# A change to a kernel

A Trainium2 kernel in raw Bass. Each change is traced through the code before it is run; then its result is given, and at the end why.

## The inputs

From the reference program:

~~~python
kernel_name = 'mk_perceiver_d2_seqx_r4_64f019'
~~~

The reference program's inputs, by name, type and shape:

~~~text
x: float32 [16, 64, 256]
ctx_1024: float32 [16, 256, 256]
mask_BxS2_ik0: int32 [16, 256]
L0_xattn_ln_l_w: float32 [256]
L0_xattn_ln_l_b: float32 [256]
L0_xattn_ln_c_w: float32 [256]
L0_xattn_ln_c_b: float32 [256]
L0_xattn_Wq: float32 [256, 1024]
L0_xattn_Wkv: float32 [256, 2048]
L0_xattn_Wo: float32 [1024, 256]
L0_xattn_bo: float32 [256]
L0_attn_wq: float32 [256, 64]
L0_attn_bq: float32 [64]
L0_attn_wqc: float32 [64, 128]
L0_attn_bqc: float32 [128]
L0_attn_wqr: float32 [256, 128]
L0_attn_bqr: float32 [128]
L0_attn_wkv: float32 [256, 64]
L0_attn_bkv: float32 [64]
L0_attn_wkr: float32 [256, 128]
L0_attn_bkr: float32 [128]
L0_attn_wkc: float32 [64, 128]
L0_attn_bkc: float32 [128]
L0_attn_wv: float32 [64, 256]
L0_attn_bv: float32 [256]
L0_attn_wo: float32 [256, 256]
L0_attn_bo: float32 [256]
L0_ffn_ln1_g: float32 [256]
L0_ffn_ln1_b: float32 [256]
L0_ffn_ln2_g: float32 [256]
L0_ffn_ln2_b: float32 [256]
L0_ffn_Wq: float32 [256, 256]
L0_ffn_Wk: float32 [256, 256]
L0_ffn_Wv: float32 [256, 256]
L0_ffn_Wo: float32 [256, 256]
L0_ffn_Wg: float32 [256, 8]
L0_ffn_W1: float32 [8, 256, 1024]
L0_ffn_b1: float32 [8, 1024]
L0_ffn_W2: float32 [8, 1024, 256]
L0_ffn_b2: float32 [8, 256]
L1_xattn_Wq: float32 [256, 256]
L1_xattn_bq: float32 [256]
L1_xattn_Wk: float32 [256, 256]
L1_xattn_bk: float32 [256]
L1_xattn_Wv: float32 [256, 256]
L1_xattn_bv: float32 [256]
L1_xattn_Wo: float32 [256, 256]
L1_xattn_bo: float32 [256]
L1_attn_W_Q: float32 [256, 256]
L1_attn_W_K: float32 [256, 256]
L1_attn_W_V: float32 [256, 256]
L1_attn_W_O: float32 [256, 256]
L1_ffn_k0: bool [512, 1024]
L1_ffn_k1: bool [1024, 1024]
L1_ffn_k2: bool [1024, 256]
L1_ffn_s0: float32 []
L1_ffn_s1: float32 []
L1_ffn_s2: float32 []
~~~

## The kernel

This version passes the check below. Parts that the changes do not touch are left out, as marked.

~~~python
from contextlib import ExitStack
import numpy as np
import concourse.bass as bass
from concourse import mybir
F32 = mybir.dt.float32
F32R = mybir.dt.float32r
BF16 = mybir.dt.bfloat16
U8 = mybir.dt.uint8
U32 = mybir.dt.uint32
I32 = mybir.dt.int32
ALU = mybir.AluOpType
ACT = mybir.ActivationFunctionType
AX_X = mybir.AxisListType.X
P = 128
B, N, D, S = 16, 64, 256, 256
T = B * N // P
KD = D // P
H = 16
INNER = 1024
E, F = 8, 1024
FT = F // P
# ... lines 22 to 25 left out
COLS = {}
# ... lines 27 to 31 left out
def build(nc, a, out, upto=9):
    with ExitStack() as ctx:
        at = [(nc.sbuf_base + 31) // 32 * 32]
        def sb(name, shape, dt=F32):
            size = int(np.prod(shape[1:])) * (1 if dt == U8 else 2 if dt == BF16 else 4)
            here = at[0]
            at[0] += (size + 31) // 32 * 32
            assert at[0] <= nc.sbuf_usable_end, (name, at[0])
            return nc.alloc_sbuf_tensor_at(name, shape, dt, offset=here)
        def sem(name):
            return ctx.enter_context(nc.semaphore(name))
        ps = ctx.enter_context(nc.psum_tensor("ps", [P, 8, 512], F32))
# ... lines 44 to 61 left out
        ln_ve = sb("ln_ve", [P, 5])
# ... lines 63 to 68 stand in the diff
        mark = at[0]
# ... lines 70 to 73 left out
            g["lat"] = sb(tag + "lat", [P, D])
# ... lines 75 to 84 left out
            g["rinv"] = sb(tag + "rinv", [P, 2, 4])
            g["nmax"] = sb(tag + "nmax", [P, 2, 4])
            return g
        X0 = cross_buffers("x0", 8, INNER)
# ... lines 89 to 94 left out
        hT = sb("hT", [P, KD, P])
        qT = sb("qT", [P, KD, P])
        kTs = sb("kTs", [P, KD, P])
        cqkvT = sb("cqkvT", [P, P])
# ... lines 99 to 103 left out
        vbd = [sb(f"vbd{i}", [P, 2, 8, 2, 16]) for i in range(2)]
# ... lines 105 to 109 left out
        ffw0 = sb("ffw0", [P, KD, F], F32R)
        ffw1 = sb("ffw1", [P, FT, F], F32R)
        ffw2 = sb("ffw2", [P, FT, D], F32R)
        ffraw = sb("ffraw", [P, 2, 2, F], U8)
# ... lines 114 to 133 left out
        X1 = cross_buffers("x1", KD, D, h1_at)
# ... lines 135 to 142 left out
        ld = {k: sem("ld_" + k) for k in ("x", "const", "x0w", "mla", "sq0", "sq1", "xw", "pad", "wg", "b2")}
# ... lines 144 to 146 left out
        setup = sem("setup")
# ... lines 148 to 154 stand in the diff
            with e.Fori(0, T // 2 - 1) as i:
                for s in range(2):
# ... lines 157 to 162 stand in the diff
                last = nc.vector.bn_stats(ln_st[:, i, :], src)
            last.then_inc(ln_stats, 1)
            dve.wait_ge(ln_stats, idx + 1)
            dve.sem_inc(dve_go, 1)
            for i in range(len(srcs)):
                last = nc.vector.bn_aggr(ln_mv[:, i, :], ln_st[:, i, :])
            last.then_inc(ln_aggr, 1)
        def ln_rstd_pool(pool, k, idx):
            pool.wait_ge(ln_aggr, idx + 1)
            nc.gpsimd.tensor_tensor(ln_ve[:, 0:k], ln_mv[:, 0:k, 1], eps[:, 0:k], ALU.add).then_inc(ln_eps, 1)
            pool.wait_ge(ln_eps, idx + 1)
            nc.gpsimd.tensor_tensor(ln_rs[:, 0:k], ln_ve[:, 0:k], neghalf[:, 0:k], ALU.pow).then_inc(ln_rstd, 1)
        def ln_apply(dve, srcs, dsts, idx):
            dve.wait_ge(ln_rstd, idx + 1)
# ... lines 177 to 182 stand in the diff
                fill_done0 = sem(f"x{l}_fill_done0")
# ... lines 184 to 201 left out
                y_done = sem(f"x{l}_y_done")
# ... lines 203 to 209 stand in the diff
            c.first = {k: c.fills.index(k) for k in ("cT", "lat", "k", "v", "q")}
            c.kg = 8 if l == 0 else KD
            c.fill_done, c.fill_free = (c.fill_done0, c.fill_done1), (c.fill_free0, c.fill_free1)
# ... lines 213 to 220 stand in the diff
                kind, i, bank, m = c.fills[j], j - c.first[c.fills[j]], j % 2, c.per * t + j // 2
# ... lines 222 to 231 stand in the diff
                    for tok in range(4):
                        last = nc.tensor.transpose(dst[:, tok * P:tok * P + P], src[:, tok, i * P:i * P + P], ident)
                elif kind == "lat":
                    last = nc.tensor.transpose(dst[:, 0:P], g["lat"][:, i * P:i * P + P], ident)
# ... lines 236 to 278 left out
            def pad2(t, b):
                one = padneg[:, bass.ds(2 * t + b, 1), :]
# ... lines 281 to 290 left out
            def values(t, s, un):
# ... lines 292 to 297 left out
                for j in range(4):
                    p = 4 * hf + j
                    for kt in range(2):
                        if l == 0:
                            dst, w = ps[:, XV, j * P:j * P + P], g["v"][s][:, 2 * b + kt, p * P:p * P + P]
                        else:
                            dst, w = ps[32 * j:32 * j + 32, XV, 0:P], g["v"][s][:, 2 * b + kt, p * 32:p * 32 + 32]
                        last = nc.tensor.matmul(dst, w, g["pT"][un % 2][:, 2 * j + kt, :], start=(kt == 0), stop=(kt == 1))
                last.then_inc(c.pv_done, 1)
            def project(t):
                pe.wait_ge(c.y_free, t + 1)
                pe.wait_ge(c.pv_free, 4 * t + 5)
                for k in range(c.kg):
                    last = nc.tensor.matmul(ps[:, XY, 0:D], g["attT"][:, k, :], g["wo"][:, k, :], start=(k == 0), stop=(k == c.kg - 1))
                last.then_inc(c.y_done, 1)
# ... lines 313 to 331 left out
        def evacuate(eng, c, t, s, j):
            g, l = c.g, c.l
            kind, i, bank, m = c.fills[j], j - c.first[c.fills[j]], j % 2, c.per * t + j // 2
            src = ps[:, XF[bank], :]
# ... lines 336 to 365 left out
        def act_cross(act, c):
            g, l = c.g, c.l
            def exps(t, un):
                n, slot = 4 * t + un, un % 2
                act.wait_ge(c.clip_done, n + 1)
                for j in range(4):
# ... lines 372 to 374 left out
                    else:
                        if j == 0:
                            act.wait_ge(c.p_free, n + 1)
                        last = nc.scalar.activation(g["p"][slot][:, j, :], ps[:, XS + j // 2, (j % 2) * S:(j % 2) * S + S], ACT.Exp,
                                                    bias=g["nmax"][:, slot, j:j + 1], scale=0.25, accum_out=g["sum"][:, slot, j:j + 1])
# ... lines 380 to 391 left out
            def step(t, s, nxt):
# ... lines 393 to 403 left out
                    move_pT(t, un)
# ... lines 405 to 411 stand in the diff
                    srcs = [g["cin"][:, s, k, :] for k in range(4)] + [xt]
# ... lines 413 to 429 stand in the diff
                        for bank in range(2):
                            dve.wait_ge(c.fill_free[bank], c.per * t + c.first["k"] // 2 + 1)
# ... lines 432 to 458 left out
            def pick(t, un):
# ... lines 460 to 467 left out
                else:
                    nc.vector.tensor_scalar(g["pv0"][:, :], ps[:, XV, 0:N], par_of[:, 0:1], vec("xbv", hf), ALU.mult, ALU.add).then_inc(c.pv0_done, 1)
# ... lines 470 to 481 stand in the diff
                for s in range(2):
# ... lines 483 to 496 left out
            def step(t, s, nxt, more):
                for un in range(4):
# ... lines 499 to 514 left out
                    if more and un < 3:
                        if un == 1:
# ... lines 517 to 536 stand in the diff
                nc.gpsimd.tensor_tensor(g["p"][slot][:, :, :], g["p"][slot][:, :, :],
                                        g["rinv"][:, slot, :].rearrange("p (j o) -> p j o", o=1).broadcast_to((P, 4, S)),
                                        ALU.mult).then_inc(c.norm_done, 1)
# ... lines 540 to 544 left out
            with pool.Fori(0, T // 2 - 1) as i:
                for s in range(2):
                    t = 2 * i + s
                    scale_p(t, 1)
                    norm(t + 2, 0)
                    scale_p(t, 2)
# ... lines 551 to 560 stand in the diff
            lat_ps = sem("sa_lat_ps")
            lat = sem("sa_lat")
# ... lines 563 to 565 left out
            rope = sem("sa_rope")
# ... lines 567 to 573 stand in the diff
            max = sem("sa_max")
# ... lines 575 to 577 left out
            rinv = sem("sa_rinv")
            norm = sem("sa_norm")
# ... lines 580 to 584 left out
            y_free = sem("sa_y_free")
# ... lines 586 to 602 stand in the diff
                    last.then_inc(SA.lat_ps, 1)
# ... lines 604 to 608 left out
                    pe.wait_ge(SA.lat, g + 1)
# ... lines 610 to 634 stand in the diff
                pe.wait_ge(SA.kbd, g + 1)
# ... lines 636 to 643 left out
            def probs_T(t):
                g = g0 + t
                pe.wait_ge(SA.norm, g + 1)
                for j in range(8):
                    last = nc.tensor.transpose(ps[:, 5 + j // 4, (j % 4) * P:(j % 4) * P + P],
                                               pr[:, 2 * j:2 * j + 2, :].rearrange("p h n -> p (h n)"), ident)
                last.then_inc(SA.pT_ps, 1)
            def values(t, s):
                g = g0 + t
                pe.wait_ge(SA.pT, g + 1)
                pe.wait_ge(SA.vbd, g + 2)
                pe.wait_ge(SA.y_free, g + 1)
                for j in range(8):
                    for b in range(2):
                        last = nc.tensor.matmul(ps[32 * (j % 4):32 * (j % 4) + 32, 7, (j // 4) * P + 64 * b:(j // 4) * P + 64 * b + 64],
                                                vbd[s][:, b, j, :, :].rearrange("p a d -> p (a d)"), prT[:, j, 64 * b:64 * b + 64],
                                                start=True, stop=True, skip_group_check=True)
                last.then_inc(SA.att_ps, 1)
# ... lines 662 to 667 left out
                last.then_inc(SA.y_ps, 1)
# ... lines 669 to 687 stand in the diff
                act.wait_ge(SA.hT_ps, g0 + t + 1)
                if L == 1:
                    for k in range(KD):
                        last = nc.scalar.activation(hT[:, k, :], ps[:, 0, k * P:k * P + P], ACT.Identity, bias=vec("ln1_b", k), scale=vec("ln1_g", k))
# ... lines 692 to 710 stand in the diff
                nc.scalar.activation(pr[:, :, :], pr[:, :, :], ACT.Exp, scale=0.25).then_inc(SA.exp, 1)
            def probs_T(t):
                act.wait_ge(SA.pT_ps, g0 + t + 1)
# ... lines 714 to 746 stand in the diff
                cos, sin = cst[:, C_COS:C_COS + P], cst[:, C_SIN:C_SIN + P]
                for i, (bias, tab) in enumerate((("bqr", cos), ("bqs", sin), ("bkr", cos), ("bks", sin))):
                    last = nc.vector.scalar_tensor_tensor(rope[:, i, :], ps[:, 2, i * P:i * P + P], vec(bias), tab, ALU.add, ALU.mult)
                last.then_inc(SA.roped0, 1)
                dve.wait_ge(SA.roped0, g + 1)
# ... lines 752 to 759 stand in the diff
                last.then_inc(SA.vbd, 1)
            def spread_k(t):
# ... lines 762 to 768 stand in the diff
                        last = nc.vector.tensor_tensor(kbd[:, hf, b, :, :], src.rearrange("p (o n) -> p o n", o=1).broadcast_to((P, 8, N)),
                                                       head_of.rearrange("p (h o) -> p h o", o=1).broadcast_to((P, 8, N)), ALU.mult)
                last.then_inc(SA.kbd, 1)
            def softmax_a(t):
                g = g0 + t
                sc = ps[:, 3:5, :].rearrange("p a (h n) -> p (a h) n", n=N)
                dve.wait_ge(SA.s_ps, g + 1)
                nc.vector.tensor_reduce(smax[:, :], sc, AX_X, ALU.max).then_inc(SA.max, 1)
                dve.wait_ge(SA.max, g + 1)
                nc.vector.tensor_tensor(pr[:, :, :], sc, smax[:, :].rearrange("p (h o) -> p h o", o=1).broadcast_to((P, H, N)),
                                        ALU.subtract).then_inc(SA.sub, 1)
            def softmax_b(t):
                g = g0 + t
                dve.wait_ge(SA.exp, g + 1)
                nc.vector.tensor_reduce(ssum[:, :], pr[:, :, :], AX_X, ALU.add).then_inc(SA.sum, 1)
                dve.wait_ge(SA.sum, g + 1)
                nc.vector.reciprocal(srinv[:, :], ssum[:, :]).then_inc(SA.rinv, 1)
            def attention(t):
                dve.wait_ge(SA.att_ps, g0 + t + 1)
                if L == 0:
                    for k in range(KD):
                        last = nc.vector.tensor_scalar(sattT[:, k, :], ps[:, 7, k * P:k * P + P], vec("bv0", k), None, ALU.add)
# ... lines 791 to 797 stand in the diff
                dve.wait_ge(SA.y_ps, g + 1)
                first = ut if L == 1 else xt
                nc.vector.tensor_tensor(first, ps[:, 7, 256:512], first, ALU.add).then_inc(SA.y_free, 1)
                dve.wait_ge(SA.y_free, g + 2)
                if L == 0:
                    nc.vector.tensor_tensor(xt, xt, rows[:, 1, :], ALU.add).then_inc(SA.x_done, 1)
                elif L == 1:
# ... lines 805 to 867 stand in the diff
            router_ps = sem("mo_router_ps")
# ... lines 869 to 881 left out
            w1_free = sem("mo_w1_free")
# ... lines 883 to 891 stand in the diff
                last.then_inc(MO.mT_ps, 1)
            tiles(pe, lambda t, s, nxt: rows_T(t, s))
# ... lines 894 to 929 left out
            def step(e, s, nxt):
                hidden(e, s, 1)
                outputs(e, s, 0)
                if nxt:
                    hidden(e + 1, 1 - s, 0)
                outputs(e, s, 1)
            tiles(pe, step)
        def act_moe(act):
            act.sem_inc(MO.mT, 2)
            act.sem_inc(MO.w1_free, 4)
            def rows_T(t, s, nxt):
                act.wait_ge(MO.mT_ps, t + 1)
                act.sem_inc(act_go, 1)
                for k in range(KD):
                    last = nc.scalar.activation(mT[:, k, bass.ds(t * P, P)], ps[:, s, k * P:k * P + P], ACT.Identity,
                                                bias=vec("ln2_b", k), scale=vec("ln2_g", k))
                last.then_inc(MO.mT, 1)
# ... lines 947 to 954 left out
            def hidden(e, s, c):
                for f in range(FT):
                    act.wait_ge(MO.w1_ps, 16 * e + 8 * c + f + 1)
                    act.sem_inc(act_go, 1)
                    nc.scalar.activation(h1[c][:, f, :], ps[:, f % 4, :], ACT.Gelu_apprx_tanh,
                                         bias=col[:, bass.ds(e * FT + (COLS["b1"][0] + f), 1)]).then_inc(MO.w1_free, 1)
            def step(e, s, nxt):
                for c in range(2):
# ... lines 963 to 973 stand in the diff
                if nxt:
# ... lines 975 to 1016 left out
            dve.sem_inc(MO.w2_free, 4)
            def step(e, s, nxt):
                for c in range(2):
                    for i in range(4):
                        n = 8 * e + 4 * c + i
                        dve.wait_ge(MO.w2_ps, n + 1)
# ... lines 1023 to 1033 stand in the diff
            xT_hi = sem("ff_xT_hi")
# ... lines 1035 to 1042 left out
        PIECES = [("w0", 0), ("w0", 1), ("w1", 0), ("w1", 1), ("w1", 2), ("w1", 3), ("w2", 0)]
        def pool_ff_weights(pool):
            for n, (w, i) in enumerate(PIECES):
# ... lines 1046 to 1049 left out
                if w == "w1":
                    last = nc.gpsimd.tensor_scalar(ffw1[:, 2 * i:2 * i + 2, :], raw[:, :, :], 2.0, -1.0, ALU.mult, ALU.add)
# ... lines 1052 to 1071 stand in the diff
                    last.then_inc(FF.xT_ps, 1)
# ... lines 1073 to 1092 left out
        def act_ff(act):
            act.sem_inc(FF.r_free, 4)
            act.wait_ge(FF.scale, 2)
            with act.Fori(0, 2) as c:
# ... lines 1097 to 1099 left out
                for layer in range(2):
                    for f in range(FT):
                        n = 16 * c + 8 * layer + f
                        act.wait_ge(FF.r_ps, n + 1)
# ... lines 1104 to 1110 stand in the diff
                dve.sem_inc(k, v)
            dve.wait_ge(SA.y_free, 3 * T + 1)
# ... lines 1113 to 1122 stand in the diff
                for layer, dst in enumerate((f0, f1)):
                    for f in range(FT):
                        n = 16 * c + 8 * layer + f
                        dve.wait_ge(FF.r_free, n + 5)
                        nc.vector.tensor_copy(dst[0][:, f, :], fh[f % 2][:, :]).then_inc(FF.hi, 1)
                        dve.wait_ge(FF.hi, n + 1)
                        nc.vector.tensor_tensor(dst[1][:, f, :], fh[f % 2][:, :], dst[0][:, f, :].bitcast(F32), ALU.subtract).then_inc(FF.split, 1)
                        dve.wait_ge(FF.split, n + 1)
                        dve.sem_inc(FF.h_free, 1)
                for i in range(4):
# ... lines 1133 to 1140 stand in the diff
                sp.dma_start(dst, src).then_inc(s, 16)
            def weight(name):
                return a[name].rearrange("(k p) n -> p k n", p=P)
            def ctx_tile(l, t, s):
                sp.dma_start((X0, X1)[l]["cin"][:, s, :, :], y_at[bass.ds(t, 1), :, :, :].rearrange("o p k d -> p (o k) d")).then_inc(ld_ctx[l][s], 16)
            def expert(e, s):
                sp.dma_start(ew1[s][:, :, :], a["L0_ffn_W1"][bass.ds(e, 1), :, :].rearrange("o (k p) n -> p (o k) n", p=P)).then_inc(ld_e[s], 16)
                sp.dma_start(ew2[s][:, :, :], a["L0_ffn_W2"][bass.ds(e, 1), :, :].rearrange("o (k p) n -> p (o k) n", p=P)).then_inc(ld_e[s], 16)
# ... lines 1149 to 1161 left out
            sp.wait_ge(pool_setup, 4)
# ... lines 1163 to 1168 left out
            for i, w in enumerate("QKVO"):
# ... lines 1170 to 1176 stand in the diff
            sp.wait_ge(pool_setup, 6)
            whole(b2[0:E, :], a["L0_ffn_b2"], ld["b2"])
            for i, w in enumerate(("Wq", "Wk", "Wv", "Wo")):
                whole(xw[:, :, i, :], weight("L1_xattn_" + w), ld["xw"])
            for e in range(2):
                expert(e, e)
            for n, (w, i) in enumerate(PIECES):
                sp.wait_ge(FF.raw_free, n + 1)
                if w == "w0":
                    for half in range(2):
                        whole(ffraw[:, n % 2, half, :], a["L1_ffn_k0"][half * D + i * P:half * D + i * P + P, :], ld_ff[n % 2])
                elif w == "w1":
                    whole(ffraw[:, n % 2, :, :], weight("L1_ffn_k1")[:, 2 * i:2 * i + 2, :], ld_ff[n % 2])
                else:
                    whole(ffraw[:, n % 2, :, :].rearrange("p a n -> p (a n)").rearrange("p (k d) -> p k d", d=D), weight("L1_ffn_k2"), ld_ff[n % 2])
            if upto >= 2:
                with sp.Fori(0, E // 2 - 1) as i:
                    for s in range(2):
                        sp.wait_ge(MO.w2_ps, 8 * (2 * i + s) + 8)
# ... lines 1196 to 1210 left out
            else:
                s_, v_ = [(X[0].x_done, T), (SA.x_done, T), (MO.w2_free, 8 * E + 4), (X[1].x_done, T), (SA.y_free, 3 * T + 1)][upto]
                sp.wait_ge(s_, v_)
                sp.dma_start(out_v[:, 0:4, :], x[:, 0:4, :]).then_inc(stored, 16)
                sp.dma_start(out_v[:, 4:8, :], x[:, 4:8, :]).then_inc(stored, 16)
            if upto < 5:
                for k, v in (("b2", 16), ("xw", 64), ("wg", 16), ("sq0", 64), ("sq1", 64), ("mla", 160)):
                    sp.wait_ge(ld[k], v)
# ... lines 1219 to 1225 stand in the diff
            nc.gpsimd.memset(neghalf[:, :], -0.5).then_inc(pool_setup, 1)
            nc.gpsimd.memset(eps[:, :], EPS).then_inc(pool_setup, 1)
# ... lines 1228 to 1232 left out
            pool.wait_ge(X[0].x_done, T)
            nc.gpsimd.memset(b2[:, :], 0.0).then_inc(pool_setup, 1)
            pool.wait_ge(ld["pad"], 16)
            nc.gpsimd.tensor_scalar(padneg[0:1, :, :], maskrow[0:1, :, :], 0.0, NEG, ALU.is_equal, ALU.mult).then_inc(pool_setup, 1)
            nc.gpsimd.memset(gate[:, :, :], 0.0).then_inc(pool_setup, 1)
            if upto >= 1:
                pool_self(pool, 0)
            if upto >= 2:
                pool_self(pool, 1)
                pool_moe(pool)
            pool_ff_weights(pool)
            if upto >= 3:
# ... lines 1245 to 1252 stand in the diff
            act_cross(act, X[0])
# ... lines 1254 to 1344 left out
~~~

## The check

Each version is built for the chip and then run in the instruction-level simulator with its race detector on. The run must end, and the outputs must be finite and agree with the reference within bounds. A version can fail by a data race, a semaphore race, a deadlock, NaN or inf, wrong values, a read of memory that it has not written, or a refusal by the build. The simulator fills memory that was never written with NaN and refuses most reads of bytes that still belong to an earlier tile.

## Change 1, to the kernel above

~~~diff
--- before.py
+++ after.py
@@ -63,6 +63,12 @@
         ln_rs = sb("ln_rs", [P, 5])
         neghalf = sb("neghalf", [P, 5])
         eps = sb("eps", [P, 5])
+        rn_st = sb("rn_st", [P, 6])
+        rn_cur = sb("rn_cur", [P, 2, 2])
+        rn_tmp = sb("rn_tmp", [P, 4])
+        rn_mean = sb("rn_mean", [P, T])
+        rn_rs = sb("rn_rs", [P, T])
+        rn_rs2 = sb("rn_rs2", [P, T])
         def vec(name, i=0):
             at0, _ = COLS[name]
             return col[:, at0 + i:at0 + i + 1]
@@ -148,7 +154,8 @@
         pool_setup = sem("pool_setup")
         ln_stats, ln_aggr, ln_eps, ln_rstd = (sem(k) for k in ("ln_stats", "ln_aggr", "ln_eps", "ln_rstd"))
         ln_done = sem("ln_done")
-        dve_go, act_go = sem("dve_go"), sem("act_go")
+        dve_go, act_go, pool_go = sem("dve_go"), sem("act_go"), sem("pool_go")
+        rn_stats, rn_aggr, rn_eps, rn_twice, rn_rstd, rn_done = (sem(k) for k in ("rn_stats", "rn_aggr", "rn_eps", "rn_twice", "rn_rstd", "rn_done"))
         stored = sem("stored")
         block = ctx.enter_context(nc.Block())
         def tiles(e, step):
@@ -157,6 +164,12 @@
                     step(2 * i + s, s, True)
             step(T - 2, 0, True)
             step(T - 1, 1, False)
+        def tiles2(e, step):
+            with e.Fori(0, T // 2 - 1) as i:
+                for s in range(2):
+                    step(2 * i + s, s, True, True)
+            step(T - 2, 0, True, False)
+            step(T - 1, 1, False, False)
         def ln_statistics(dve, srcs, idx):
             dve.sem_inc(dve_go, 1)
             for i, src in enumerate(srcs):
@@ -177,6 +190,39 @@
             for i, (src, dst) in enumerate(zip(srcs, dsts)):
                 last = nc.vector.tensor_scalar(dst, src, ln_mv[:, i, 0:1], ln_rs[:, i:i + 1], ALU.subtract, ALU.mult)
             last.then_inc(ln_done, 1)
+        ROW_BASE = {k: i * T for i, k in enumerate(("mla", "ffn", "moe", "x1", "attn", "mlp"))}
+        def row_statistics(dve, src, s, idx):
+            dve.wait_ge(rn_rstd, idx + 1)
+            dve.sem_inc(dve_go, 1)
+            nc.vector.bn_stats(rn_st[:, :], src).then_inc(rn_stats, 1)
+            dve.wait_ge(rn_stats, idx + 1)
+            dve.sem_inc(dve_go, 1)
+            nc.vector.bn_aggr(rn_cur[:, s, :], rn_st[:, :]).then_inc(rn_aggr, 1)
+        def row_rstd(pool, t, s, phase):
+            idx = ROW_BASE[phase] + t
+            var, one = rn_cur[:, s, 1:2], bass.ds(t, 1)
+            pool.wait_ge(rn_aggr, idx + 1)
+            nc.gpsimd.tensor_tensor(rn_tmp[:, 0:1], var, eps[:, 0:1], ALU.add).then_inc(rn_eps, 1)
+            nc.gpsimd.tensor_copy(rn_mean[:, one], rn_cur[:, s, 0:1])
+            pool.wait_ge(rn_eps, idx + 1)
+            if phase != "ffn":
+                pool.sem_inc(pool_go, 1)
+                nc.gpsimd.tensor_tensor(rn_rs[:, one], rn_tmp[:, 0:1], neghalf[:, 0:1], ALU.pow).then_inc(rn_rstd, 1)
+                return
+            rs, v2, rs2 = rn_tmp[:, 1:2], rn_tmp[:, 2:3], rn_tmp[:, 3:4]
+            for i, (dst, p, q, op) in enumerate(((rs, rn_tmp[:, 0:1], neghalf[:, 0:1], ALU.pow), (v2, var, rs, ALU.mult), (v2, v2, rs, ALU.mult),
+                                                 (v2, v2, eps[:, 0:1], ALU.add), (rs2, v2, neghalf[:, 0:1], ALU.pow))):
+                nc.gpsimd.tensor_tensor(dst, p, q, op).then_inc(rn_twice, 1)
+                pool.wait_ge(rn_twice, 5 * t + i + 1)
+            pool.sem_inc(pool_go, 1)
+            nc.gpsimd.tensor_copy(rn_rs[:, one], rs)
+            nc.gpsimd.tensor_tensor(rn_rs2[:, one], rs2, rs, ALU.mult).then_inc(rn_rstd, 1)
+        def row_apply(dve, t, src, dsts, phase):
+            idx, one = ROW_BASE[phase] + t, bass.ds(t, 1)
+            dve.wait_ge(rn_rstd, idx + 3)
+            for dst, rs in zip(dsts, (rn_rs, rn_rs2)):
+                last = nc.vector.tensor_scalar(dst, src, rn_mean[:, one], rs[:, one], ALU.subtract, ALU.mult)
+            last.then_inc(rn_done, 1)
         XS, XF, XT, XV, XY = 0, (2, 3), (4, 5), 6, 7
         def cross(l):
             class c:
@@ -203,7 +249,7 @@
                 y_free = sem(f"x{l}_y_free")
                 x_done = sem(f"x{l}_x_done")
                 q_spread = sem(f"x{l}_q_spread")
-            c.l, c.g = l, (X0, X1)[l]
+            c.l, c.g, c.next = l, (X0, X1)[l], ("mla", "attn")[l]
             c.fills = ["cT"] * 2 + ["lat"] * 2 + ["q"] * 2 + (["k"] * 8 + ["v"] * 8 if l == 0 else ["k"] * 2 + ["v"] * 2)
             c.groups = ((0, 8), (8, 12), (12, 16), (16, 22)) if l == 0 else ((0, 6), (6, 7), (7, 8), (8, 10))
             c.per = len(c.fills) // 2
@@ -213,8 +259,6 @@
             c.pT_done, c.pT_free = (c.pT_done0, c.pT_done1), (c.pT_free0, c.pT_free1)
             return c
         X = [cross(0), cross(1)]
-        LN_BASE = {"x0": 0, "mla": 2 * T, "ffn": 3 * T, "moe": 5 * T, "x1": 6 * T, "attn": 7 * T, "mlp": 8 * T}
-        LN_COUNT = 9 * T
         def pe_cross(pe, c):
             g, l = c.g, c.l
             def fill(t, s, j):
@@ -222,10 +266,10 @@
                 dst = ps[:, XF[bank], :]
                 if j == 0:
                     if l == 0:
-                        pe.wait_ge(ln_done, LN_BASE["x0"] + 2 * t + 2)
+                        pe.wait_ge(ln_done, 2 * t + 2)
                     else:
                         pe.wait_ge(ld_ctx[1][s], 8 * (t - s) + 16)
-                        pe.wait_ge(ln_done, LN_BASE["x1"] + t + 1)
+                        pe.wait_ge(rn_done, ROW_BASE["x1"] + t + 1)
                 pe.wait_ge(c.fill_free[bank], m + 1)
                 if kind == "cT":
                     src = g["cn"] if l == 0 else g["cin"][:, s]
@@ -405,7 +449,6 @@
             tiles(act, step)
         def dve_cross(dve, c):
             g, l = c.g, c.l
-            base = LN_BASE["x0" if l == 0 else "x1"]
             def norm(t, s, part):
                 xt = x[:, bass.ds(t, 1), :].rearrange("p a d -> p (a d)")
                 if l == 0:
@@ -413,17 +456,15 @@
                     dsts = [g["cn"][:, k, :] for k in range(4)] + [g["lat"][:, :]]
                     if part == 0:
                         dve.wait_ge(ld_ctx[0][s], 8 * (t - s) + 16)
-                        ln_statistics(dve, srcs, base + 2 * t)
+                        ln_statistics(dve, srcs, 2 * t)
                     elif part == 1:
-                        ln_apply(dve, srcs, dsts, base + 2 * t)
-                        dve.wait_ge(ln_done, base + 2 * t + 1)
-                        ln_statistics(dve, [g["lat"][:, :]], base + 2 * t + 1)
+                        ln_apply(dve, srcs, dsts, 2 * t)
+                        dve.wait_ge(ln_done, 2 * t + 1)
+                        ln_statistics(dve, [g["lat"][:, :]], 2 * t + 1)
                     else:
-                        ln_apply(dve, [g["lat"][:, :]], [g["lat"][:, :]], base + 2 * t + 1)
-                elif part == 0:
-                    ln_statistics(dve, [xt], base + t)
+                        ln_apply(dve, [g["lat"][:, :]], [g["lat"][:, :]], 2 * t + 1)
                 elif part == 1:
-                    ln_apply(dve, [xt], [g["lat"][:, :]], base + t)
+                    row_apply(dve, t, xt, [g["lat"][:, :]], "x1")
             def spread_q(t, s):
                 for i in range(KD):
                     if i == 0:
@@ -470,12 +511,16 @@
                     dve.wait_ge(c.pv0_done, n + 1)
                     last = nc.vector.scalar_tensor_tensor(g["attT"][:, hf, cols], ps[:, XV, N:2 * N], par_of[:, 1:2], g["pv0"][:, :], ALU.mult, ALU.add)
                 last.then_inc(c.pv_free, 1)
-            def residual(t):
+            def residual(t, s):
                 xt = x[:, bass.ds(t, 1), :].rearrange("p a d -> p (a d)")
                 dve.wait_ge(c.y_done, t + 1)
                 nc.vector.tensor_tensor(xt, ps[:, XY, 0:D], xt, ALU.add).then_inc(c.y_free, 1)
                 dve.wait_ge(c.y_free, t + 2)
                 nc.vector.tensor_tensor(xt, xt, rows[:, 0 if l == 0 else 2, :], ALU.add).then_inc(c.x_done, 1)
+                dve.wait_ge(c.x_done, t + 1)
+                row_statistics(dve, xt, s, ROW_BASE[c.next] + t)
+            if l == 0:
+                dve.sem_inc(rn_rstd, 2)
             for k, v in ((c.fill_free[1], 1), (c.s_free, 1), (c.pT_free[1], 1), (c.pv_free, 1), (c.y_free, 1), (c.p_free, 2)):
                 dve.sem_inc(k, v)
             if l == 0:
@@ -517,20 +562,13 @@
                             dve.wait_ge(c.fill_done[0], c.per * (t + 1) + 2)
                             dve.wait_ge(c.fill_done[1], c.per * (t + 1) + 2)
                         norm(t + 2, s, un)
-                residual(t)
-            with dve.Fori(0, T // 2 - 1) as i:
-                for s in range(2):
-                    step(2 * i + s, s, True, True)
-            step(T - 2, 0, True, False)
-            step(T - 1, 1, False, False)
+                residual(t, s)
+            tiles2(dve, step)
         def pool_cross(pool, c):
             g, l = c.g, c.l
-            base = LN_BASE["x0" if l == 0 else "x1"]
             def norm(t, part):
                 if l == 0:
-                    ln_rstd_pool(pool, (5, 1)[part], base + 2 * t + part)
-                elif part == 0:
-                    ln_rstd_pool(pool, 1, base + t)
+                    ln_rstd_pool(pool, (5, 1)[part], 2 * t + part)
             def scale_p(t, un):
                 n, slot = 4 * t + un, un % 2
                 pool.wait_ge(c.rinv_done, n + 1)
@@ -551,10 +589,14 @@
                     norm(t + 2, 1)
                     scale_p(t, 3)
                     scale_p(t + 1, 0)
+                    row_rstd(pool, t, s, c.next)
             for un in range(1, 8):
                 scale_p(T - 2 + un // 4, un % 4)
+                if un == 4:
+                    row_rstd(pool, T - 2, 0, c.next)
+            row_rstd(pool, T - 1, 1, c.next)
         y_at = ctx_views(a["ctx_1024"])
-        LAYERS = ("mla", "ffn", "attn")
+        LAYERS, NEXT = ("mla", "ffn", "attn"), ("ffn", "moe", "mlp")
         class SA:
             hT_ps = sem("sa_hT_ps")
             hT = sem("sa_hT")
@@ -567,7 +609,8 @@
             qk_ps = sem("sa_qk_ps")
             q_ps = sem("sa_q_ps")
             q = sem("sa_q")
-            kv_ps = sem("sa_kv_ps")
+            k_ps = sem("sa_k_ps")
+            v_ps = sem("sa_v_ps")
             kbd = sem("sa_kbd")
             vbd = sem("sa_vbd")
             s_ps = sem("sa_s_ps")
@@ -586,17 +629,17 @@
             x_done = sem("sa_x_done")
         def pe_self(pe, L):
             sq = w_sq[0 if L == 1 else 1]
-            per = 2 if L == 1 else 1
-            base, g0 = LN_BASE[LAYERS[L]], T * L
+            g0, v_bank = T * L, 1 if L == 0 else 2
             def rows_T(t):
-                pe.wait_ge(ln_done, base + per * t + per)
+                pe.wait_ge(rn_done, ROW_BASE[LAYERS[L]] + t + 1)
+                if not isinstance(t, int) or t > 0:
+                    pe.wait_ge(SA.q, g0 + t)
                 for k in range(KD):
                     last = nc.tensor.transpose(ps[:, 0, k * P:k * P + P], h[:, k * P:k * P + P], ident)
                 last.then_inc(SA.hT_ps, 1)
-            def project(t, s):
+            def project_qk(t):
                 g = g0 + t
                 pe.wait_ge(SA.hT, g + 1)
-                pe.wait_ge(SA.vbd, g + 1)
                 if L == 0:
                     for k in range(KD):
                         last = nc.tensor.matmul(ps[:, 0, 256:384], w_mla[:, k, 0:P], hT[:, k, :], start=(k == 0), stop=(k == 1))
@@ -610,25 +653,25 @@
                     nc.tensor.matmul(ps[:, 0, 384:512], w_mlac[:, 0:P], cqkvT[:, :], start=True, stop=True)
                     nc.tensor.matmul(ps[:, 0, 0:P], w_mlac[:, P:2 * P], cqkvT[:, :], start=True, stop=True).then_inc(SA.q_ps, 1)
                 else:
-                    for i in range(KD):
-                        for k in range(KD):
-                            last = nc.tensor.matmul(ps[:, 0, 256 + i * P:384 + i * P], sq[:, k, 0, i * P:i * P + P], hT[:, k, :],
-                                                    start=(k == 0), stop=(k == 1))
-                    last.then_inc(SA.q_ps, 1)
-                    for i in range(KD):
-                        for k in range(KD):
-                            nc.tensor.matmul(ps[:, 1, i * P:i * P + P], sq[:, k, 1, i * P:i * P + P], hT[:, k, :],
-                                             start=(k == 0), stop=(k == 1))
+                    for bank, at0, w, done in ((1, 0, 1, SA.k_ps), (0, 256, 0, SA.q_ps)):
+                        for i in range(KD):
+                            for k in range(KD):
+                                last = nc.tensor.matmul(ps[:, bank, at0 + i * P:at0 + i * P + P], sq[:, k, w, i * P:i * P + P], hT[:, k, :],
+                                                        start=(k == 0), stop=(k == 1))
+                        last.then_inc(done, 1)
+            def project_v(t):
+                g = g0 + t
+                pe.wait_ge(SA.vbd, g + 1)
                 ks = 1 if L == 0 else KD
                 for b in range(2):
                     for k in range(ks):
                         for par in range(2):
                             w = w_mlac[:, 2 * P:2 * P + D] if L == 0 else sq[:, k, 2, :]
                             v_in = cqkvT[:, 64 * b:64 * b + 64] if L == 0 else hT[:, k, 64 * b:64 * b + 64]
-                            last = nc.tensor.matmul(ps[64 * par:64 * par + 64, 1, 256 + P * b:256 + P * b + P], v_in,
+                            last = nc.tensor.matmul(ps[64 * par:64 * par + 64, v_bank, 256 + P * b:256 + P * b + P], v_in,
                                                     w.rearrange("p (j a d) -> p a j d", a=2, d=16)[:, par, :, :],
                                                     start=(k == 0), stop=(k == ks - 1), skip_group_check=True)
-                last.then_inc(SA.kv_ps, 1)
+                last.then_inc(SA.v_ps, 1)
             def scores(t):
                 g = g0 + t
                 pe.wait_ge(SA.q, g + 1)
@@ -669,19 +712,25 @@
             pe.wait_ge(ld["mla"] if L == 0 else ld["sq0"] if L == 1 else ld["sq1"], 160 if L == 0 else 64)
             pe.wait_ge(setup, 5)
             rows_T(0)
-            project(0, 0)
+            project_qk(0)
+            project_v(0)
+            rows_T(1)
             scores(0)
-            def step(t, s, nxt):
-                if nxt:
-                    rows_T(t + 1)
+            project_qk(1)
+            project_v(1)
+            def step(t, s, nxt, more):
                 probs_T(t)
-                if nxt:
-                    project(t + 1, 1 - s)
-                values(t, s)
+                if more:
+                    rows_T(t + 2)
                 if nxt:
                     scores(t + 1)
+                if more:
+                    project_qk(t + 2)
+                values(t, s)
+                if more:
+                    project_v(t + 2)
                 output(t)
-            tiles(pe, step)
+            tiles2(pe, step)
         def act_self(act, L):
             g0 = T * L
             def rows_T(t):
@@ -692,19 +741,19 @@
                 else:
                     last = nc.scalar.activation(hT[:, :, :], ps[:, 0, 0:256], ACT.Copy)
                 last.then_inc(SA.hT, 1)
+            def latent(t):
+                act.wait_ge(SA.lat_ps, g0 + t + 1)
+                nc.scalar.activation(cqkvT[:, :], ps[:, 0, 256:384], ACT.Gelu, bias=vec("bqkv")).then_inc(SA.lat, 1)
             def project(t):
                 g = g0 + t
+                act.wait_ge(SA.q_ps, g + 1)
                 if L == 0:
-                    act.wait_ge(SA.lat_ps, g + 1)
-                    nc.scalar.activation(cqkvT[:, :], ps[:, 0, 256:384], ACT.Gelu, bias=vec("bqkv")).then_inc(SA.lat, 1)
-                    act.wait_ge(SA.q_ps, g + 1)
                     nc.scalar.activation(qT[:, 0, :], ps[:, 0, 384:512], ACT.Gelu, bias=vec("bqc"))
                     nc.scalar.activation(kTs[:, 0, :], ps[:, 0, 0:P], ACT.Gelu, bias=vec("bkc"))
                     act.wait_ge(SA.rope, g + 1)
                     nc.scalar.activation(qT[:, 1, :], rope[:, 0, :], ACT.Gelu)
                     nc.scalar.activation(kTs[:, 1, :], rope[:, 2, :], ACT.Gelu).then_inc(SA.q, 1)
                 else:
-                    act.wait_ge(SA.q_ps, g + 1)
                     nc.scalar.activation(qT[:, :, :], ps[:, 0, 256:512], ACT.Copy).then_inc(SA.q, 1)
             def exps(t):
                 act.wait_ge(SA.sub, g0 + t + 1)
@@ -714,33 +763,34 @@
                 for i in range(2):
                     last = nc.scalar.activation(prT[:, 4 * i:4 * i + 4, :], ps[:, 5 + i, :], ACT.Copy)
                 last.then_inc(SA.pT, 1)
-            rows_T(0)
-            project(0)
-            exps(0)
-            def step(t, s, nxt):
+            for t in range(2):
+                rows_T(t)
+                if L == 0:
+                    latent(t)
+                project(t)
+                if t == 0:
+                    exps(t)
+            def step(t, s, nxt, more):
+                probs_T(t)
+                if more:
+                    rows_T(t + 2)
+                    if L == 0:
+                        latent(t + 2)
+                    else:
+                        project(t + 2)
                 if nxt:
-                    rows_T(t + 1)
-                probs_T(t)
-                if nxt:
-                    project(t + 1)
                     exps(t + 1)
-            tiles(act, step)
+                if more and L == 0:
+                    project(t + 2)
+            tiles2(act, step)
         def dve_self(dve, L, x_sem, x_val):
-            per = 2 if L == 1 else 1
-            base, g0 = LN_BASE[LAYERS[L]], T * L
-            def norm_a(t):
-                xt = x[:, bass.ds(t, 1), :].rearrange("p a d -> p (a d)")
-                ln_statistics(dve, [xt], base + per * t)
-            def norm_b(t):
+            g0 = T * L
+            def norm(t):
                 xt = x[:, bass.ds(t, 1), :].rearrange("p a d -> p (a d)")
                 ut = u[:, bass.ds(t, 1), :].rearrange("p a d -> p (a d)")
                 if not isinstance(t, int) or g0 + t > 0:
                     dve.wait_ge(SA.hT_ps, g0 + t)
-                ln_apply(dve, [xt], [ut if L == 1 else h[:, :]], base + per * t)
-                if L == 1:
-                    dve.wait_ge(ln_done, base + per * t + 1)
-                    ln_statistics(dve, [ut], base + per * t + 1)
-                    ln_apply(dve, [ut], [h[:, :]], base + per * t + 1)
+                row_apply(dve, t, xt, [ut, h[:, :]] if L == 1 else [h[:, :]], LAYERS[L])
             def rotate(t):
                 g = g0 + t
                 dve.wait_ge(SA.rope_ps, g + 1)
@@ -752,8 +802,8 @@
                 nc.vector.tensor_tensor(rope[:, 0, :], rope[:, 0, :], rope[:, 1, :], ALU.add)
                 nc.vector.tensor_tensor(rope[:, 2, :], rope[:, 2, :], rope[:, 3, :], ALU.add).then_inc(SA.rope, 1)
             def spread_v(t, s):
-                dve.wait_ge(SA.kv_ps, g0 + t + 1)
-                v = ps[:, 1, 256:512].rearrange("p (b j d) -> p b j d", b=2, j=8)
+                dve.wait_ge(SA.v_ps, g0 + t + 1)
+                v = ps[:, 1 if L == 0 else 2, 256:512].rearrange("p (b j d) -> p b j d", b=2, j=8)
                 for par in range(2):
                     r = slice(64 * par, 64 * par + 64)
                     last = nc.vector.tensor_copy(vbd[s][r, :, :, par, :], v[r, :, :, :])
@@ -762,7 +812,7 @@
                 if L == 0:
                     dve.wait_ge(SA.q, g0 + t + 1)
                 else:
-                    dve.wait_ge(SA.kv_ps, g0 + t + 1)
+                    dve.wait_ge(SA.k_ps, g0 + t + 1)
                 for hf in range(KD):
                     for b in range(2):
                         src = kTs[:, hf, 64 * b:64 * b + 64] if L == 0 else ps[:, 1, hf * P + 64 * b:hf * P + 64 * b + 64]
@@ -791,7 +841,7 @@
                 else:
                     last = nc.vector.tensor_copy(sattT[:, :, :], ps[:, 7, 0:256])
                 last.then_inc(SA.att, 1)
-            def residual(t):
+            def residual(t, s):
                 g = g0 + t
                 xt = x[:, bass.ds(t, 1), :].rearrange("p a d -> p (a d)")
                 ut = u[:, bass.ds(t, 1), :].rearrange("p a d -> p (a d)")
@@ -805,63 +855,55 @@
                     nc.vector.tensor_tensor(xt, xt, ut, ALU.add).then_inc(SA.x_done, 1)
                 else:
                     dve.sem_inc(SA.x_done, 1)
+                if L == 0:
+                    dve.wait_ge(SA.x_done, g + 1)
+                row_statistics(dve, ut if L == 1 else xt, s, ROW_BASE[NEXT[L]] + t)
             dve.wait_ge(x_sem, x_val)
             if L == 0:
                 dve.sem_inc(SA.vbd, 1)
                 dve.sem_inc(SA.y_free, 1)
                 for s in range(2):
                     nc.vector.memset(vbd[s][:, :, :, :, :], 0.0).then_inc(setup, 1)
-            def prepare(t, s):
+            for t in range(2):
+                norm(t)
+                if t == 1:
+                    softmax_a(0)
                 if L == 0:
                     rotate(t)
-                    spread_v(t, s)
-                    spread_k(t)
-                else:
-                    spread_k(t)
-                    spread_v(t, s)
-            norm_a(0)
-            norm_b(0)
-            prepare(0, 0)
-            softmax_a(0)
-            norm_a(1)
-            norm_b(1)
-            softmax_b(0)
+                spread_k(t)
+                if t == 1:
+                    softmax_b(0)
+                spread_v(t, t)
             def step(t, s, nxt, more):
                 if more:
-                    norm_a(t + 2)
-                if nxt:
-                    prepare(t + 1, 1 - s)
-                attention(t)
+                    norm(t + 2)
                 if nxt:
                     softmax_a(t + 1)
                 if more:
-                    norm_b(t + 2)
-                residual(t)
+                    if L == 0:
+                        rotate(t + 2)
+                    else:
+                        spread_k(t + 2)
                 if nxt:
                     softmax_b(t + 1)
-            with dve.Fori(0, T // 2 - 1) as i:
-                for s in range(2):
-                    step(2 * i + s, s, True, True)
-            step(T - 2, 0, True, False)
-            step(T - 1, 1, False, False)
+                attention(t)
+                if more:
+                    spread_v(t + 2, s)
+                    if L == 0:
+                        spread_k(t + 2)
+                residual(t, s)
+            tiles2(dve, step)
         def pool_self(pool, L):
-            per = 2 if L == 1 else 1
-            base, g0 = LN_BASE[LAYERS[L]], T * L
-            def norm(t):
-                for i in range(per):
-                    ln_rstd_pool(pool, 1, base + per * t + i)
             def scale_p(t):
-                pool.wait_ge(SA.rinv, g0 + t + 1)
+                pool.wait_ge(SA.rinv, T * L + t + 1)
                 nc.gpsimd.tensor_tensor(pr[:, :, :], pr[:, :, :], srinv[:, :].rearrange("p (h o) -> p h o", o=1).broadcast_to((P, H, N)),
                                         ALU.mult).then_inc(SA.norm, 1)
-            norm(0)
-            norm(1)
+            def step(t, s, nxt):
+                if nxt:
+                    scale_p(t + 1)
+                row_rstd(pool, t, s, NEXT[L])
             scale_p(0)
-            with pool.Fori(0, T // 2 - 1) as i:
-                for s in range(2):
-                    norm(2 * i + s + 2)
-                    scale_p(2 * i + s + 1)
-            scale_p(T - 1)
+            tiles(pool, step)
         class MO:
             mT_ps = sem("mo_mT_ps")
             mT = sem("mo_mT")
@@ -883,9 +925,8 @@
             w2_ps = sem("mo_w2_ps")
             w2_free = sem("mo_w2_free")
         def pe_moe(pe):
-            base = LN_BASE["moe"]
             def rows_T(t, s):
-                pe.wait_ge(ln_done, base + t + 1)
+                pe.wait_ge(rn_done, ROW_BASE["moe"] + t + 1)
                 pe.wait_ge(MO.mT, t + 1)
                 for k in range(KD):
                     last = nc.tensor.transpose(ps[:, s, k * P:k * P + P], h[:, k * P:k * P + P], ident)
@@ -963,11 +1004,8 @@
                     hidden(e, s, c)
             tiles(act, step)
         def dve_moe(dve):
-            base = LN_BASE["moe"]
             def norm(t):
-                ut = u[:, bass.ds(t, 1), :].rearrange("p a d -> p (a d)")
-                ln_statistics(dve, [ut], base + t)
-                ln_apply(dve, [ut], [h[:, :]], base + t)
+                row_apply(dve, t, u[:, bass.ds(t, 1), :].rearrange("p a d -> p (a d)"), [h[:, :]], "moe")
             dve.wait_ge(SA.x_done, 2 * T)
             norm(0)
             def step_norm(t, s, nxt):
@@ -1023,11 +1061,15 @@
                         dve.wait_ge(MO.w2_free, n + 1)
                         nc.vector.scalar_tensor_tensor(x[:, 4 * c + i, :], ps[:, 4 + i, 0:D], gate[:, 4 * c + i, bass.ds(e, 1)], x[:, 4 * c + i, :],
                                                        ALU.mult, ALU.add).then_inc(MO.w2_free, 1)
+                        if not nxt:
+                            dve.wait_ge(MO.w2_free, n + 5)
+                            row_statistics(dve, x[:, 4 * c + i, :], i % 2, ROW_BASE["x1"] + 4 * c + i)
             tiles(dve, step)
         def pool_moe(pool):
-            tiles(pool, lambda t, s, nxt: ln_rstd_pool(pool, 1, LN_BASE["moe"] + t))
+            tiles(pool, lambda t, s, nxt: row_rstd(pool, t, s, "x1"))
         class FF:
             raw_free = sem("ff_raw_free")
+            w0 = sem("ff_w0")
             w = sem("ff_w")
             scale = sem("ff_scale")
             xT_ps = sem("ff_xT_ps")
@@ -1052,20 +1094,21 @@
                 else:
                     last = nc.gpsimd.tensor_scalar(ffw2[:, :, :], raw.rearrange("p a n -> p (a n)").rearrange("p (k d) -> p k d", d=D), 2.0, -1.0, ALU.mult, ALU.add)
                 last.then_inc(FF.w, 1)
-                pool.wait_ge(FF.w, n + 1)
+                pool.wait_ge(FF.w, n + 1 - KD)
                 pool.sem_inc(FF.raw_free, 1)
         def dve_ff_weights(dve):
             dve.sem_inc(FF.raw_free, 2)
             for n in range(KD):
                 dve.wait_ge(ld_ff[n], 32)
-                nc.vector.tensor_tensor(ffw0[:, n, :], ffraw[:, n, 0, :], ffraw[:, n, 1, :], ALU.subtract).then_inc(FF.w, 1)
-                dve.wait_ge(FF.w, n + 1)
+                nc.vector.tensor_tensor(ffw0[:, n, :], ffraw[:, n, 0, :], ffraw[:, n, 1, :], ALU.subtract).then_inc(FF.w0, 1)
+                dve.wait_ge(FF.w0, n + 1)
                 dve.sem_inc(FF.raw_free, 1)
         def pe_ff(pe):
-            pe.wait_ge(FF.w, len(PIECES))
+            pe.wait_ge(FF.w0, KD)
+            pe.wait_ge(FF.w, len(PIECES) - KD)
             with pe.Fori(0, 2) as c:
                 for i in range(4):
-                    pe.wait_ge(ln_done, LN_BASE["mlp"] + 4 * c + i + 1)
+                    pe.wait_ge(rn_done, ROW_BASE["mlp"] + 4 * c + i + 1)
                     pe.wait_ge(FF.xT, 4 * c + i + 1)
                     for k in range(KD):
                         last = nc.tensor.transpose(ps[:, i % 2, k * P:k * P + P], h[:, k * P:k * P + P], ident)
@@ -1104,7 +1147,6 @@
                         act.wait_ge(FF.h_free, n + 1)
                         nc.scalar.activation(fh[f % 2][:, :], ps[:, 2 + f % 4, :], ACT.Relu, scale=ffs[:, layer:layer + 1]).then_inc(FF.r_free, 1)
         def dve_ff(dve):
-            base = LN_BASE["mlp"]
             nc.vector.tensor_scalar(ffs[:, 0:1], vec("s0"), 4.0, None, ALU.mult).then_inc(FF.scale, 1)
             nc.vector.tensor_scalar(ffs[:, 1:2], vec("s1"), 2.0, None, ALU.mult).then_inc(FF.scale, 1)
             for k, v in ((FF.xT, 2), (FF.h_free, 2), (FF.y_free, 2)):
@@ -1113,10 +1155,9 @@
             with dve.Fori(0, 2) as c:
                 for i in range(4):
                     xt = x[:, bass.ds(4 * c + i, 1), :].rearrange("p a d -> p (a d)")
-                    ln_statistics(dve, [xt], base + 4 * c + i)
                     if i > 0:
                         dve.wait_ge(FF.xT_ps, 4 * c + i)
-                    ln_apply(dve, [xt], [h[:, :]], base + 4 * c + i)
+                    row_apply(dve, 4 * c + i, xt, [h[:, :]], "mlp")
                     dve.wait_ge(FF.xT_hi, 4 * c + i + 1)
                     nc.vector.tensor_tensor(fxT[1][:, :, i * P:i * P + P], ps[:, i % 2, 0:D].rearrange("p (k n) -> p k n", k=2),
                                             fxT[0][:, :, i * P:i * P + P].bitcast(F32), ALU.subtract).then_inc(FF.xT, 1)
@@ -1133,8 +1174,6 @@
                     xt = x[:, bass.ds(4 * c + i, 1), :].rearrange("p a d -> p (a d)")
                     dve.wait_ge(FF.y_ps, 4 * c + i + 1)
                     nc.vector.scalar_tensor_tensor(xt, ps[:, 6 + i % 2, 0:D], vec("s2"), xt, ALU.mult, ALU.add).then_inc(FF.y_free, 1)
-        def pool_ff(pool):
-            tiles(pool, lambda t, s, nxt: ln_rstd_pool(pool, 1, LN_BASE["mlp"] + t))
         @block.sync
         def _(sp):
             def whole(dst, src, s):
@@ -1170,7 +1209,7 @@
                 whole(w_sq[1][:, :, i, :], weight("L1_attn_W_" + w), ld["sq1"])
             with sp.Fori(0, T // 2 - 1) as i:
                 for s in range(2):
-                    sp.wait_ge(ln_done, LN_BASE["x0"] + 2 * (2 * i + s) + 2)
+                    sp.wait_ge(ln_done, 2 * (2 * i + s) + 2)
                     ctx_tile(0, 2 * i + s + 2, s)
             sp.wait_ge(X[0].x_done, T)
             whole(maskrow[0:1, :, :], a["mask_BxS2_ik0"].rearrange("(o b) s -> o b s", o=1), ld["pad"])
@@ -1219,7 +1258,8 @@
                 for i in range(2):
                     sp.wait_ge(ld_e[i], 32)
             sp.wait_ge(stored, 32)
-            sp.wait_ge(dve_go, 2 * LN_COUNT)
+            sp.wait_ge(dve_go, 2 * (2 * T + len(ROW_BASE) * T))
+            sp.wait_ge(pool_go, len(ROW_BASE) * T)
             sp.wait_ge(act_go, T + 2 * E * FT)
         @block.gpsimd
         def _(pool):
@@ -1245,8 +1285,6 @@
                 pool_cross(pool, X[1])
             if upto >= 4:
                 pool_self(pool, 2)
-            if upto >= 5:
-                pool_ff(pool)
         @block.scalar
         def _(act):
             act.wait_ge(ld["const"], 48)
~~~

### Trace

1. Hunks in order.
- SBUF: adds `rn_st`, `rn_cur`, `rn_tmp`, `rn_mean`, `rn_rs`, `rn_rs2`, under 200 bytes per partition.
- Semaphores: adds `pool_go` and `rn_*`. Adds the `tiles2` helper.
- Adds `ROW_BASE` (mla 0, ffn 8, moe 16, x1 24, attn 32, mlp 40), `row_statistics` (DVE), `row_rstd` (Pool) and `row_apply` (DVE).
- Cross: `ln_done` is used only for x0. `residual(t, s)` ends with `row_statistics`. Pool runs `row_rstd` for the next phase.
- Self: `kv_ps` splits into `k_ps` and `v_ps`, with v in bank 2 for L≥1. The pipeline prepares tile t+2 in banks 0, 1 and 2. All four engines are reordered.
- MoE: `norm` becomes `row_apply`. Statistics for x1 move into the last expert step. `pool_moe` now computes x1 rows.
- FF: adds `FF.w0`. `pool_ff` is removed, and mlp rows come from `pool_self(2)`.
- SP: final totals change.

2. Row counters. `rn_rstd` starts at 2. Row idx's statistics wait for `idx + 1`, so rows through idx-2 are finished and slot `rn_cur[:, s, :]` is free. For row 0 that is 2 ≥ 1. `row_apply` waits for `idx + 3`, which is 2 plus rows 0..idx. For x1 tile 0 that is 27. `rn_done` rises once per `row_apply`, in phase order, so `ROW_BASE["x1"] + t + 1` = 25 at t=0 matches. Slot parity holds, since T=8 is even and MoE uses `i % 2`.

3. Are the statistics' inputs complete? Cross waits `x_done, t + 1`. Self L=0 waits `x_done, g + 1`. L=1 reads `ut` after `y_free, g + 2`, and L=2 reads `xt` after the same wait. MoE waits `MO.w2_free, n + 5`: 4 initial plus n+1 gives exactly n+5. Each read follows its writer's completion.

4. Reuse of `rn_st` and `rn_tmp`. `bn_stats` for idx may issue while `bn_aggr` of idx-1 is not known to be complete; the only wait covers idx-2. This is an earlier read followed by a write on one queue. VectorE is strict FIFO. On Pool, add, copy and pow act on each core's own 16 partitions, and each core takes instructions in order. `rn_mean`'s copy has no increment of its own and relies on the later pow's. The Trainium skill does not state how a race detector treats this, so some doubt remains.

5. Self attention, PSUM bank 0. Does `rows_T(t+2)` overwrite q still being read by ACT? PE waits `SA.q, g0 + t` for tile t, meaning tile t-1's q has been copied out. L=1 bank 1: `project_qk(t+2)` follows `scores(t+1)`, which waited for kbd, so DVE's reads of k are over. Bank 2: `project_v` waits `SA.vbd, g + 1`, which with the initial 1 means `spread_v` of tile t-1 is done. Disjoint in time.

6. Self attention, SBUF. hT for t+2 is written after `hT_ps`, issued after `project_v(t+1)` on PE. `pr` is rewritten by `softmax_a(t+1)` after `s_ps`, which PE issues after `probs_T(t)`. `vbd[s]` for t+2 is written after `attention(t)` waited `att_ps`. `kbd` for t+2 follows `softmax_a(t+1)`, so `scores(t+1)` has read it. No overlap here.

7. Start order in self. DVE: norm(0), rotate, spread_k, spread_v, norm(1) (waits `hT_ps` 1), softmax_a(0). PE: rows_T(0), qk(0), v(0), rows_T(1), scores(0), qk(1). ACT reaches exps(0) before rows_T(1), and exps(0) needs softmax_a(0), which DVE issues before rotate(1). Pool's `scale_p(0)` follows softmax_b(0). It advances.

8. The moved Pool wait. Before the change, `pool_moe` ran `ln_rstd_pool(..., LN_BASE["moe"] + t)`, needing only normalisation statistics taken before the experts. Now it runs `row_rstd(pool, t, s, "x1")`, whose first wait is `rn_aggr, 24 + t + 1`. Who produces `rn_aggr` 25? Only `if not nxt: ... row_statistics(dve, x[:, 4 * c + i, :], ...)`. With E=8, `tiles` gives `nxt` False only at e=7. Pool therefore sits at `rn_aggr` ≥ 25 until the last expert's outputs.

9. What lies behind it on Pool? `pool_moe(pool)` is followed by `pool_ff_weights(pool)`, order unchanged. Its pieces increment `FF.raw_free`. Starting value: DVE adds 2, then `dve_ff_weights` adds KD=2, at most 4. Pool's piece 2 gives the fifth.

10. Who needs the fifth? SP, in `for n, (w, i) in enumerate(PIECES)`, waits `FF.raw_free, n + 1`. n=0..3 need 1..4 and can pass. n=4, piece ("w1", 2), needs 5. Only after all seven pieces does SP enter `with sp.Fori(0, E // 2 - 1)`, which waits `MO.w2_ps, 8 * (2 * i + s) + 8` as each slot empties, the refill loop. Before the pieces only `for e in range(2): expert(e, e)` was issued.

11. Can the experts finish with only two loaded? `ew1` and `ew2` have two slots, and experts 2..7 must come through SP's later loop, whose body is partly left out. The slot-release wait in it marks it as the refill, and no other printed line loads an expert. PE at expert 2 cannot get its weights, so DVE never reaches e=7.

12. The cycle: Pool waits `rn_aggr` 25; that needs expert 7 on DVE; that needs SP's expert loads; SP waits `raw_free` 5; that needs Pool's piece 2, queued behind Pool's wait. Could `FF.w` relief break it? `pool.wait_ge(FF.w, n + 1 - KD)` counts correctly (1 for n=2), but Pool never gets there. The loop is closed.

13. Remaining places. `dve_go` total is 2·(16+48)=128: x0 gives 2·16 and rows give 2·48. `pool_go` gets one per row, 48. FF waits `w0` 2 and `w` 5, matching 2+5 pieces. The mlp rows come from `pool_self(2)`, so removing `pool_ff` loses nothing.

14. Weighing: the cycle in step 12 holds on every schedule and is met in the MoE phase. The same-queue reuse in step 4 would be met sooner but is ordered by FIFO engines and is only a possibility. The forecast is a hang: SP stuck on `FF.raw_free` and Pool on `rn_aggr`.

Verdict before the run: it deadlocks (chance of passing: 4 in 100).

### Result

The version deadlocked.

~~~text
DeadlockException: Deadlock detected!
simulate(): machine quiescent with 16 timeline(s) still parked — deadlock:
  core 0 I-1314: parked on SemWait { wait: SyncWait { sync_type: semaphore, id: 198, ant_name: Some("sa_sub"), wait_mode: sem_ge_imm, wait_value: Some(9), wait_reg: None }, receive_overhead_ns: 8 }
  core 0 I-254: parked on SemWait { wait: SyncWait { sync_type: semaphore, id: 229, ant_name: Some("ff_raw_free"), wait_mode: sem_ge_imm, wait_value: Some(5), wait_reg: None }, receive_overhead_ns: 0 }
  core 0 I-3025: parked on SemWait { wait: SyncWait { sync_type: semaphore, id: 192, ant_name: Some("sa_k_ps"), wait_mode: sem_ge_imm, wait_value: Some(9), wait_reg: None }, receive_overhead_ns: 7 }
[cut]
~~~

## Trying a fix

DVE's line is `sa_k_ps` >= 9: `spread_k(0)` of layer 1 waits `g0 + t + 1` with `g0` = T = 8. The change split `kv_ps`, and `SA.k_ps` is incremented only in the `else` of `project_qk`; layer 0 adds none, so the count is at most 1 when tile 0 needs it. ACT's `sa_sub` >= 9 follows, since `softmax_a(0)` lies behind that wait. The wait must count from layer 1: `g0 - T + t + 1`, which needs no empty increments in layer 0. The printed message is cut. SP's `ff_raw_free` >= 5 is only early here, but steps 8 to 12 show a second cycle behind it, resting on the likely refill loop. `pool_ff_weights` therefore goes before `pool_moe`, keeping the x1 statistics where the change put them.

~~~diff
--- before.py
+++ after.py
@@ -813,5 +813,5 @@
                     dve.wait_ge(SA.q, g0 + t + 1)
                 else:
-                    dve.wait_ge(SA.k_ps, g0 + t + 1)
+                    dve.wait_ge(SA.k_ps, g0 - T + t + 1)
                 for hf in range(KD):
                     for b in range(2):
@@ -1280,6 +1280,7 @@
             if upto >= 2:
                 pool_self(pool, 1)
+            pool_ff_weights(pool)
+            if upto >= 2:
                 pool_moe(pool)
-            pool_ff_weights(pool)
             if upto >= 3:
                 pool_cross(pool, X[1])
~~~

Layer 1 now waits for 1 to 8 and layer 2 for 9 to 16, exactly what PE supplies. Pool frees the raw slots before it waits for `rn_aggr` 25, so SP can reach the expert loads. The moved conversions write `ffw1` and `ffw2` slightly earlier, which would matter only if left-out lines alias them. Later phases have not yet been run with the change, so a hidden race remains possible, but the printed counts agree. Chance of passing: 80 in 100.

The patched version failed with a data race.

~~~text
RaceCondition: Single-core race (core 0)
WRITE(rn_tmp_71) without proper synchronization with prior op READ(rn_tmp_71) which is Pool instruction #187, but this WRITE is only synchronized with Pool instructions through #185.
Prior Instruction I-661 :  PL TensorTensor out=[dt.float32@rn_rs_73_set:R[Pool_tmp_662][[8, 128], [1, 1]]] in=[dt.float32@rn_tmp_71_set:[[4, 128], [1, 1]], dt.float32@neghalf_67_set:[[5, 128], [1, 1]]] op=AluOpType.pow  update:S[rn_rstd]++1
Current Instruction I-671 :  PL TensorTensor wait:S[rn_aggr]>=R[Pool_tmp_668] out=[dt.float32@rn_tmp_71_set:[[4, 128], [1, 1]]] in=[dt.float32@rn_cur_70_set+3:[[4, 128], [1, 1]], dt.float32@eps_68_set:[[5, 128], [1, 1]]] op=AluOpType.add  update:S[rn_eps]++1
~~~

### A second try, on top of the first

The first fault is gone and one that it hid now shows: a `pow` followed by another row through `rn_aggr` fits layer 1, whose statistics run only past `spread_k(0)`; `mla` is ordered through `norm_done`, and `ffn` takes the `rn_twice` path. Row idx's `pow` (#187) reads `rn_tmp[:, 0:1]`; row idx+1's `add` rewrites it. That `add` waits `rn_aggr` alone, and `row_statistics` for idx+1 waits `rn_rstd` idx+2, that is 2 plus rows 0 to idx-1, so row idx's `pow` is not covered; Pool's own `rn_eps` wait reaches #185. The single `rn_tmp` of the change needs row idx-1's `rn_rstd`, count idx+2. `row_rstd` is the one place serving every phase, `pool_moe` and `pool_self(2)` included; waiting on DVE would waste the second `rn_cur` slot.

~~~diff
--- before.py
+++ after.py
@@ -202,4 +202,5 @@
             idx = ROW_BASE[phase] + t
             var, one = rn_cur[:, s, 1:2], bass.ds(t, 1)
+            pool.wait_ge(rn_rstd, idx + 2)
             pool.wait_ge(rn_aggr, idx + 1)
             nc.gpsimd.tensor_tensor(rn_tmp[:, 0:1], var, eps[:, 0:1], ALU.add).then_inc(rn_eps, 1)
~~~

Before row idx, `rn_rstd` holds 2 from DVE plus idx finished rows, so the wait is met exactly and only by increments earlier in Pool's own order; it can close no cycle. `rn_st` is already covered by DVE's waits on `x_done`, `y_free` or `w2_free`. The later phases remain unrun, and left-out lines around the moved weight conversion could still hold a race. Chance of passing: 80 in 100.

The patched version passed the check.

The check passes, but the version was not run on a chip. The index and the wait cure the deadlock and the race; no run tested the Pool move alone, and it rests on a guess at the refill loop. "only by increments earlier in Pool's own order" is false: the first 2 come from DVE's `sem_inc`. The price is that a row's `add` cannot start before the previous row's last operation completes.

## Why change 1 failed

A wait cannot ask for more increments than can precede it. This follows from the code: the old `kv_ps` rose in every layer, so a base of `g0` counted correctly there. A chip would hang too: the Trainium skill's page on debugging hangs names unsatisfiable semaphore waits as a cause.

The second fault has another rule: between these Pool instructions queue order did not satisfy the check, so a wait, direct or carried through another engine, or an explicit drain has to order the `add` after the earlier `pow`. The run shows no fault of a chip here. By the Trainium skill's GPSIMD reference, a core serves its own 16 partitions of every instruction and starts the next one after its share, and both operands of `rn_tmp` start at partition 0. The old `ln_ve` was protected through DVE. `ln_apply` waited for a row's `ln_rstd` before the next `ln_statistics`, so `ln_aggr` carried that order to Pool. The change takes statistics up to two rows ahead and breaks that chain.

The trace in hindsight. Right outcome, wrong cause. Steps 8 to 12 decided it on a Pool and SP cycle that the run had not yet reached; the patched version removes it by the new Pool order. Step 11 leaned on a partly left-out loop body.

Step 7, "It advances", is false for L=1. Step 1 listed the split of `kv_ps`, yet no step counted `k_ps` across layers.

Step 14's forecast of "the MoE phase" and "Pool on `rn_aggr`" is false: the stop is in self layer 1, where Pool's `scale_p(0)` waits for `rinv` 9, which DVE cannot give.

Step 4 saw the reuse of `rn_tmp`, and doubt about it was justified: the second run reports it as a race. Its "the only wait covers idx-2" is false for `rn_st`: before each `bn_stats` DVE also waits on `x_done`, `y_free` or `w2_free` for an operation that it issued after the previous `bn_aggr`. Step 14's "only a possibility" is therefore false for Pool under the check. Step 2 already held the needed number, rows through idx-2.

To carry over. When one semaphore is split and a new one is incremented in only some layers, recount every wait's base from the layers that increment it. When producer work moves later, list what is queued behind its consumer on the same engine. When statistics run ahead of their use, find a wait, direct or through another engine, that orders each reuse of a scratch tile after its last read.
